# A change to a kernel

A Trainium2 kernel in raw Bass. Each change is traced through the code before it is run; then its result is given, and at the end why.

## The inputs

From the reference program:

~~~python
kernel_name = 'mk_flamingo_gated_d2_seqx_r4_fdd3f1'
~~~

The reference program's inputs, by name, type and shape:

~~~text
x: float32 [32, 128, 256]
ctx_1024: float32 [32, 128, 256]
mask_BxS2_ik0: int32 [32, 128]
g_xattn: float32 [2]
g_ffn: float32 [2]
L0_xattn_Wq: float32 [256, 256]
L0_xattn_bq: float32 [256]
L0_xattn_Wk: float32 [256, 256]
L0_xattn_bk: float32 [256]
L0_xattn_Wv: float32 [256, 256]
L0_xattn_bv: float32 [256]
L0_xattn_Wo: float32 [256, 256]
L0_xattn_bo: float32 [256]
L0_ffn_Wr: float32 [256, 8]
L0_ffn_br: float32 [8]
L0_ffn_W_up: float32 [4, 256, 682]
L0_ffn_b_up: float32 [4, 682]
L0_ffn_W_down: float32 [8, 682, 256]
L0_ffn_b_down: float32 [8, 256]
L1_xattn_w_sim: float32 [768]
L1_xattn_b_sim: float32 [1]
L1_xattn_W_qv: float32 [1024, 256]
L1_xattn_b_qv: float32 [256]
L1_ffn_wg: float32 [256, 8]
L1_ffn_W: float32 [8, 256, 256]
L1_ffn_b: float32 [8, 256]
~~~

## The kernel

This version passes the check below. Parts that the changes do not touch are left out, as marked.

~~~python
import numpy as np
import concourse.bass as bass
from concourse import mybir
from contextlib import ExitStack
F32 = mybir.dt.float32
BF16 = mybir.dt.bfloat16
I32 = mybir.dt.int32
ALU = mybir.AluOpType
ACT = mybir.ActivationFunctionType
AX = mybir.AxisListType
REDUCE_MAX = bass.bass_isa.ReduceOp.max
P = 128
BATCHES, SEQ, D = 32, 128, 256
TOKENS = BATCHES * SEQ
# ... lines 15 to 17 left out
HALVES = D // P
HEADS, HD = 16, 16
EXPERTS = 8
TILES = TOKENS // P
SLOTW = 32
WIDE = D + EXPERTS
CAP = TOKENS // EXPERTS
# ... lines 25 to 28 left out
class Semaphores:
    def __init__(self, nc):
        self.nc, self.made = nc, []
    def __enter__(self):
        return self
    def new(self, name):
        self.made.append(self.nc.alloc_semaphore(name))
        return self.made[-1]
    def __exit__(self, *exc):
        if exc[0] is None:
            self.nc.clear_and_free_semaphores(self.made)
            self.nc.all_engine_barrier()
# ... lines 41 to 60 left out
def steps(engine, emit, tail):
    for k in range(4):
        emit(Step(0, k))
    with engine.Fori(1, TILES // 4 - 1) as base:
        for k in range(4):
            emit(Step(base, k))
    for k in range(4 + tail):
        emit(Step(TILES // 4 - 1, k))
# ... lines 69 to 73 left out
TOK_T = TOKENS // P
def front(nc, S, T):
# ... lines 76 to 78 left out
    with ExitStack() as ctx:
        sb = lambda n, s, d=F32: ctx.enter_context(nc.sbuf_tensor(n, s, d))
        two = lambda n, s, d=F32: [sb(f"{n}{i}", s, d) for i in range(2)]
        sem = ctx.enter_context(Semaphores(nc)).new
        ident, ident_b, x1 = S["ident"], S["ident_b"], S["x1"]
# ... lines 84 to 92 left out
        c_in, xn = two("c_in", [P, QUAD, D]), two("xn", [P, QUAD, D])
# ... lines 94 to 97 left out
        v_all = sb("v_all", [P, TILES, D])
# ... lines 99 to 106 left out
        attn, attnT = sb("attn", [P, D]), sb("attnT", [P, HALVES, P])
        vareps1 = two("b_vareps", [P, QUAD])
        stats1 = two("b_stats", [P, 6])
        ps = [ctx.enter_context(nc.psum_tensor(f"pb{i}", [P, 512], F32)) for i in range(8)]
        ps_s, ps_st, ps_ctx, ps_ctxT = ps[0:2], ps[2:4], ps[4], ps[5]
        ps_aT, ps_nmT = ps[6][:, 0:D], ps[6][0:2 * HEADS, D:D + P // 2].bitcast(BF16)
        ps_o = ps[7][:, 0:WIDE]
        ps_xq, ps_v, ps_ck = ps[2:4], ps[4:6], ps[6:8]
        ps_lgT, ps_lg = ps[0][:, 0:P], ps[1][:, 0:P]
        ps_mid, ps_key, ps_ext = ps[1][:, 0:EXPERTS], ps[1][:, 0:2 * BATCHES], ps[1][:, 0:3 * EXPERTS]
        mask_in, gates_in, made, tanh_s, chain, added_s, mask_out, key_ps, key_s = (sem("pa_" + n) for n in (
            "mask_in", "gates_in", "made", "tanh", "chain", "added", "mask_out", "key_ps", "key"))
        wk_in, wq_in, wv_in, wr_in, wo_in, filled_s = (sem("pa_" + n) for n in ("wk", "wq", "wv", "wr", "wo", "filled"))
        x_in_s, c_in_s = [sem(f"pa_x{i}") for i in range(4)], [sem(f"pa_c{i}") for i in range(2)]
        spread_s, cT_out = sem("pa_spread"), [sem(f"pa_cT_out{i}") for i in range(2)]
        (stats_s, mom0_s, ve_s, rstd_s, std_s, xn_s, ct_ps, xt_ps, ct_s, xt_s, k_ps, q_ps, v_ps, hik_s, hiq_s, lok_s, loq_s, v_s,
         mid_ps, mid_s, lgT_ps, lgT_s, lg_ps, lg_s, many_s, ext_ps, ext_s, thbo_s) = (sem("pa_" + n) for n in (
            "stats", "mom0", "ve", "rstd", "std", "xn", "ct_ps", "xt_ps", "ct", "xt", "k_ps", "q_ps", "v_ps", "hik", "hiq", "lok",
            "loq", "v", "mid_ps", "mid", "lgT_ps", "lgT", "lg_ps", "lg", "many", "ext_ps", "ext", "thbo"))
        k_out, q_out = ([sem(f"pa_{n}_out{i}") for i in range(2)] for n in ("k", "q"))
        ones_in = sem("pb_ones")
        ve1_s, rstd1_s = sem("pb_ve"), sem("pb_rstd")
# ... lines 129 to 137 stand in the diff
        is_tile = lambda t: 0 <= t < TILES
        END = TILES + 3
        of_tile = lambda t: slice(t % QUAD * P, (t % QUAD + 1) * P)
        of_quad = lambda q: slice(q * QUAD, (q + 1) * QUAD)
        dma16 = lambda q: 16 * (q // 2 + 1)
        def rows_of(stack, t, h, n):
            base = h // PAIRS * HALF
            return stack[t // QUAD % 3][base:base + n, h % PAIRS, of_tile(t)]
        @block.sync
        def _(sp):
# ... lines 148 to 155 left out
            def load_x(q):
                sp.dma_start(x1[:, of_quad(q), 0:D], x_t[:, of_quad(q), :]).then_inc(x_in_s[q % 4], 16)
# ... lines 158 to 180 left out
            def load_keys(q, half):
# ... lines 182 to 188 left out
                sp.dma_start(ks[q % 3][at + 3 * HD:at + ROWS, :, :], T["mask_row"][q * QT:(q + 1) * QT].unsqueeze(0).unsqueeze(0).broadcast_to(
# ... lines 190 to 241 left out
            for s in range(0, END):
# ... lines 243 to 250 left out
                        sp.dma_start(qs[2][r:r + 1, :, :], qs[0][r:r + 1, :, :]).then_inc(ones_in, 16)
                        sp.dma_start(ks[2][r + 1:r + 3, :, :], ks[0][r + 1:r + 3, :, :]).then_inc(ones_in, 16)
                q = s // QUAD + 2
                if q < QUADS:
                    if s % QUAD in (0, 2):
                        load_queries(q, s % QUAD // 2)
                    if s % QUAD in (1, 3):
                        load_keys(q, s % QUAD // 2)
                t = s - 2
                if is_tile(t) and t % 2:
# ... lines 261 to 267 stand in the diff
        def _(pool):
            G = nc.gpsimd
            G.memset(ident[:], 0.0).then_inc(made, 1)
            G.memset(ident_b[:], 0.0).then_inc(made, 1)
            G.memset(S["minus_half"][:], -0.5).then_inc(made, 1)
            G.memset(S["eps"][:], LN_EPS).then_inc(made, 1)
            pool.wait_ge(made, 4)
            for m in (ident, ident_b):
                G.affine_select(out=m[:], in_=m[:], compare_op=ALU.not_equal, fill=1.0, base=0,
                                pattern=[[-1, P]], channel_multiplier=1).then_inc(made, 1)
# ... lines 278 to 285 left out
            def deviations(q):
# ... lines 287 to 292 left out
                if q >= 2:
                    pool.wait_ge(xn_s, q - 1)
# ... lines 295 to 299 left out
            def widen(t):
# ... lines 301 to 303 left out
                G.tensor_tensor(v_wide[t % 2][:, :, 0:HD], v_all[:, t, :].rearrange("p (h d) -> p h d", h=HEADS),
                                S["zero"][:, 0:D].rearrange("p (h d) -> p h d", h=HEADS), ALU.add).then_inc(vw_s, 1)
# ... lines 306 to 313 left out
            def add_bias(t):
                pool.wait_ge(lg_s, t // QUAD + 1)
                pool.wait_ge(xn_s, t // QUAD + 1)
                G.tensor_tensor(x1[:, t, :], x1[:, t, :], bo[:], ALU.add).then_inc(xb_s, 1)
            def deviations1(q):
                pool.wait_ge(mom_s, (q + 1) * QUAD)
# ... lines 320 to 347 left out
        def _(dve):
# ... lines 349 to 373 left out
            def statistics(q):
# ... lines 375 to 377 left out
                for t in range(QUAD):
                    V.bn_stats(stats[:, t, :], x1[:, q * QUAD + t, 0:D]).then_inc(stats_s, 1)
                settle(nc, S, dve, stats_s, QUAD * (q + 1))
                if q >= 2:
                    dve.wait_ge(xn_s, q - 1)
# ... lines 383 to 386 left out
            def norm(q):
                dve.wait_ge(rstd_s, q + 1)
                dve.wait_ge(mom0_s, q + 1)
                if q >= 2:
                    dve.wait_ge(xt_ps, q - 1)
                for t in range(QUAD):
                    ins = V.tensor_scalar(xn[q % 2][:, t, :], x1[:, q * QUAD + t, 0:D], moments[q % 2][:, t, 0:1], rstd[q % 2][:, t:t + 1],
                                          ALU.subtract, ALU.mult)
                ins.then_inc(xn_s, 1)
# ... lines 396 to 400 left out
            def x_logits(q):
                dve.wait_ge(lg_ps, q + 1)
                dve.wait_ge(std_s, q + 1)
                V.tensor_tensor(x1[:, of_quad(q), D:WIDE], ps_lg.rearrange("p (t c) -> p t c", c=SLOTW)[:, :, 0:EXPERTS],
                                std[q % 2][:].unsqueeze(2).broadcast_to([P, QUAD, EXPERTS]), ALU.mult).then_inc(lg_s, 1)
            def values(q, j):
                dve.wait_ge(v_ps, 2 * q + j + 1)
                V.tensor_tensor(v_all[:, q * QUAD + 2 * j:q * QUAD + 2 * j + 2, :], ps_v[j][:].rearrange("p (a d) -> p a d", a=2),
                                bias_v[:].unsqueeze(1).broadcast_to([P, 2, D]), ALU.add).then_inc(v_s, 1)
# ... lines 410 to 417 left out
            def normalise(t):
# ... lines 419 to 424 left out
                if t >= 1:
                    dve.wait_ge(aT_ps, t)
                V.tensor_tensor(attn[:].rearrange("p (h d) -> p h d", h=HEADS), heads[:, :, 0:HD],
                                inv_sum[:].unsqueeze(2).broadcast_to([P, HEADS, HD]), ALU.mult).then_inc(attn_s, 1)
            def residual(t):
                dve.wait_ge(o_ps, t + 1)
                dve.wait_ge(xb_s, t + 1)
                V.scalar_tensor_tensor(x1[:, t, :], ps_o, S["tanh_g"][:, 0:1], x1[:, t, :], ALU.mult, ALU.add).then_inc(x1_s, 1)
            def statistics1(t):
                dve.wait_ge(x1_s, t + 1)
                if t >= 2:
                    dve.wait_ge(mom_s, t - 1)
                V.bn_stats(stats1[t % 2][:], x1[:, t, 0:D]).then_inc(st1_s, 1)
            def moments1(t):
                dve.wait_ge(st1_s, t + 1)
                V.bn_aggr(S["moments"][:, t, :], stats1[t % 2][:]).then_inc(mom_s, 1)
# ... lines 441 to 446 left out
            for q in range(QUADS - 1):
# ... lines 448 to 454 left out
                if q == 1:
                    key_columns()
                    dve.wait_ge(wo_in, 80)
                    V.tensor_copy(bo_many[:], bo_col[:].unsqueeze(2).broadcast_to([P, HALVES, P])).then_inc(many_s, 1)
# ... lines 459 to 500 left out
        def _(act):
            A = nc.scalar
            def turned_keys(q):
# ... lines 504 to 507 left out
                for h in range(HALVES):
                    A.activation(cT[q % 2][:, h, :], ps_ck[h][:], ACT.Copy).then_inc(ct_s, 1)
            def turned_queries(q):
# ... lines 511 to 513 left out
                for h in range(HALVES):
                    A.activation(xT[q % 2][:, h, :], ps_xq[h][:], ACT.Copy).then_inc(xt_s, 1)
            def high_parts(q, j, h):
# ... lines 517 to 520 left out
                A.activation(parts[q % 2][:, j, h, 0, :], bank[h][:], ACT.Identity, bias=bias_qk[:, j, h:h + 1]).then_inc(hi_s, 1)
            def logits_turned(q):
# ... lines 523 to 525 left out
                A.activation(lgT[:], ps_lgT, ACT.Copy).then_inc(lgT_s, 1)
            def max_out(t):
# ... lines 528 to 530 left out
                A.activation(nmT[t % 2][:], ps_nmT, ACT.Copy).then_inc(nmT_s, 1)
            def exponentials(t, u):
# ... lines 533 to 535 left out
                for b in range(2):
                    A.activation(probs[2 * u + b][:], ps_st[b][:].rearrange("p (h q) -> p h q", h=4), ACT.Exp,
                                 bias=key_cols[:, 1, t:t + 1], scale=key_cols[:, 0, t:t + 1]).then_inc(exp_s, 1)
# ... lines 539 to 564 left out
            for s in range(0, END):
                t = s - 1
                if is_tile(t):
# ... lines 568 to 570 left out
                    A.activation(ctxT[:], ps_ctx[:], ACT.Copy).then_inc(ctxT_s, 1)
# ... lines 572 to 578 left out
                if is_tile(t):
                    act.wait_ge(aT_ps, t + 1)
                    if t >= 1:
                        act.wait_ge(o_ps, t)
                    A.activation(attnT[:], ps_aT.rearrange("p (h t) -> p h t", h=HALVES), ACT.Copy).then_inc(aT_s, 1)
# ... lines 584 to 799 left out
    def __init__(self, on_sync, on_gpsimd, on_scalar, on_vector, on_tensor, first_weights=None, clear_slots=None, small_loads=None, bulk_loads=None,
                 tables_on_gpsimd=None, tables_on_vector=None, tables_on_tensor=None, idx_s=None, rows_out=None, cleared_s=None, found_a=None,
                 added=None, all_added=None, sent_s=None, stored_s=None):
        self.on_sync, self.on_gpsimd, self.on_scalar, self.on_vector, self.on_tensor = on_sync, on_gpsimd, on_scalar, on_vector, on_tensor
        self.first_weights, self.clear_slots, self.small_loads, self.bulk_loads = first_weights, clear_slots, small_loads, bulk_loads
        self.tables_on_gpsimd, self.tables_on_vector, self.tables_on_tensor = tables_on_gpsimd, tables_on_vector, tables_on_tensor
        self.idx_s, self.rows_out, self.cleared_s, self.found_a = idx_s, rows_out, cleared_s, found_a
        self.added, self.all_added, self.sent_s, self.stored_s = added, all_added, sent_s, stored_s
def route_stage(nc, S, T, sem, sb, ps):
    E, TT, N = EXPERTS, TOK_T, EXPERTS * TOK_T
# ... lines 810 to 836 left out
    place_i, place, place_half = sb("place_i", [P, CAP // P], I32), sb("place", [P, CAP // P]), sb("place_half", [P, CAP // P])
# ... lines 838 to 853 left out
    cleared_s, reach_s, sel_s = sem("pc_cleared"), sem("pc_reach"), sem("pc_sel")
    moves_s, split_s, base_s, cnta_s, end_s, ways_s = (sem("pc_" + n) for n in ("moves", "split", "base", "cnta", "end", "ways"))
    candidates = lambda i: i + 4 if i < HIGH else i + 7
    shift_s, lg_s, idx_s = (sem("pc_" + n) for n in ("shift", "lg", "idx"))
# ... lines 858 to 862 left out
    def clear_slots(sp):
        sp.dma_start(T["slots"].rearrange("(t p) d -> p t d", p=P),
                     S["zero"][:].unsqueeze(1).broadcast_to([P, TOKENS // P, ROW1])).then_inc(cleared_s, 16)
    def on_gpsimd(pool):
# ... lines 867 to 875 left out
        for c in range(3):
            nc.gpsimd.memset(limit[:, c:c + 1], (CAP - 0.5, CAP - 0.5, 2.0 * CAP - TOKENS - 1.0)[c]).then_inc(ways_s, 1)
# ... lines 878 to 889 left out
    def on_scalar(act):
# ... lines 891 to 893 left out
        nc.scalar.activation(keys[:], ps_k[:, 0:2 * P], ACT.Copy).then_inc(key_s, 1)
# ... lines 895 to 905 left out
        nc.scalar.activation(riseT[:], ps_rise[:, 0:2 * P].rearrange("p (g k) -> p g k", g=2), ACT.Copy).then_inc(riseT_s, 1)
# ... lines 907 to 914 left out
    def on_vector(dve):
        V = nc.vector
        V.tensor_tensor(logits[:], S["x1"][:, :, D:WIDE], affine[:, :, 0:1].broadcast_to([P, TT, E]), ALU.mult).then_inc(lg_s, 1)
        dve.wait_ge(lg_s, 1)
        V.tensor_tensor(logits[:], logits[:], S["br"][:].unsqueeze(1).broadcast_to([P, TT, E]), ALU.add).then_inc(lg_s, 1)
# ... lines 920 to 924 left out
        V.tensor_tensor(ex[:], lg, tmax[:].unsqueeze(2).broadcast_to([P, TT, E]), ALU.subtract).then_inc(sub_s, 1)
# ... lines 926 to 930 left out
        V.tensor_tensor(score[:], ex[:], tsum[:].unsqueeze(2).broadcast_to([P, TT, E]), ALU.mult).then_inc(sc_s, 1)
# ... lines 932 to 938 left out
        V.tensor_copy(place[:], place_i[:]).then_inc(bit_s, 1)
        dve.wait_ge(bit_s, 6)
        V.tensor_scalar(place_half[:], place[:], 0.5, None, ALU.add).then_inc(bit_s, 1)
        dve.wait_ge(ways_s, 11)
        V.tensor_tensor(moves[:], bit_f[:].unsqueeze(2).unsqueeze(3).broadcast_to([P, ROUNDS, 2, 4]),
                        ways[:].unsqueeze(1).broadcast_to([P, ROUNDS, 2, 4]), ALU.mult).then_inc(moves_s, 1)
# ... lines 945 to 986 left out
        V.tensor_scalar(part[:], high[:], found[:], float(1 << 2 * LOW), ALU.subtract, ALU.mult).then_inc(split_s, 1)
# ... lines 988 to 1002 left out
        V.tensor_copy(thr_row[:], thr[0:E, :].bitcast(F32).broadcast_to([E, P])).then_inc(row_s, 1)
# ... lines 1004 to 1022 left out
        V.tensor_tensor(rank[:], rank[:], n_above[:].unsqueeze(2).broadcast_to([P, E, TT]), ALU.add).then_inc(rank_s, 1)
# ... lines 1024 to 1044 left out
        V.tensor_tensor(behind[:], scan[:].unsqueeze(2).broadcast_to([P, E, CAP // P, TT]),
                        place[:].unsqueeze(1).unsqueeze(3).broadcast_to([P, E, CAP // P, TT]), ALU.is_le).then_inc(tiles_s, 1)
# ... lines 1047 to 1058 left out
        V.tensor_scalar(tiles[:], tiles[:], float(P), None, ALU.mult).then_inc(tiles_s, 1)
# ... lines 1060 to 1063 left out
        V.tensor_tensor(S["idx"][:], tiles[:], inside[:], ALU.add).then_inc(idx_s, 1)
    def on_tensor(pe):
        pe.wait_ge(sc_s, 1)
        for j in range(2):
            ins = nc.tensor.transpose(ps_k[:, j * P:(j + 1) * P], score[:, j * SEG:(j + 1) * SEG, :].rearrange("p t e -> p (t e)"),
                                      S["ident"][:])
        ins.then_inc(keyT_s, 1)
        pe.wait_ge(bit_s, 6)
        for i in range(ROUNDS):
            pe.wait_ge(cnta_s, i + 1)
            pe.wait_ge(cnt_s, 2 * i + 2)
            if i >= 1:
                pe.wait_ge(reach_s, i)
            nc.tensor.matmul(ps_n[:, 0:3], same[:], count[i % 2][:], start=True, stop=True).then_inc(tot_s, 1)
        pe.wait_ge(row_s, 1)
        nc.tensor.transpose(ps_t[:, 0:E], thr_row[:], S["ident"][0:E, 0:E]).then_inc(thrT_s, 1)
        pe.wait_ge(cmp_s, 2)
        pe.wait_ge(tab_s, 5)
        pe.wait_ge(thrb_s, 1)
        flat = lambda m: m[:].rearrange("p e t -> p (e t)")
        nc.tensor.matmul(ps_t[:, N:2 * N], S["ones_b"][:], flat(above), start=True, stop=True)
        running_count(nc, flat(equal), S["before"], S["ones_b"], ps_c).then_inc(cnt1_s, 1)
        pe.wait_ge(ch_s, 1)
        pe.wait_ge(sel_s, 2)
        running_count(nc, flat(chosen), upto, S["ones_b"], ps_i).then_inc(cnt2_s, 1)
        halves = lambda m, g: m[:, 4 * g:4 * g + 4, :].rearrange("p e t -> p (e t)")
        pe.wait_ge(start_s, 1)
        for g in range(2):
            ins = nc.tensor.transpose(ps_start[:, g * P:(g + 1) * P], halves(start, g), S["ident"][:])
        ins.then_inc(startT_ps, 1)
        pe.wait_ge(rise_s, 2)
        for g in range(2):
            ins = nc.tensor.transpose(ps_rise[:, g * P:(g + 1) * P], halves(rise, g), S["ident"][:])
        ins.then_inc(riseT_ps, 1)
        pe.wait_ge(riseT_s, 1)
        for g in range(2):
            pe.wait_ge(step_s, g + 1)
            for c in range(CAP // P):
                for e in range(4 * g, 4 * g + 4):
                    rows = slice(e % 4 * TT, (e % 4 + 1) * TT)
                    ins = nc.tensor.matmul(ps[e][:, c * P:(c + 1) * P], reach[rows, g, c * P:(c + 1) * P], riseT[rows, g, :],
                                           start=True, stop=True)
            ins.then_inc(look_ps, 4)
    return Stage(on_sync, on_gpsimd, on_scalar, on_vector, on_tensor, clear_slots=clear_slots, idx_s=idx_s, rows_out=out_s, cleared_s=cleared_s, found_a=found_a)
def expert_choice_stage(nc, S, T, sem, sb, ps, route):
    MT = -(-FFN // P)
    LAST = FFN - (MT - 1) * P
    ST = CAP // P
    two = lambda n, s, d=F32: [sb(f"{n}{i}", s, d) for i in range(2)]
    ident = S["ident"]
    rows, gate = two("rows", [P, ST, ROW0]), two("gate", [P, ST])
    xg, gT = two("xg", [P, ST, D]), two("gT", [P, HALVES, CAP])
    w_up, b_up, w_dn = S["w_up"], S["b_up"], S["w_dn"]
    mid = [[sb(f"mid{i}_{m}", [P, CAP if m < MT - 1 else CAP // 2]) for m in range(MT)] for i in range(2)]
    y = two("y", [P, ST, D])
    ps_t, ps_y, ps_u = ps[0:2], ps[2:4], ps[4:8]
    rows_in = [[sem(f"pd_rows{i}_{c}") for c in range(ST)] for i in range(2)]
    up_in, b_in, dn_in = ([sem(f"pd_{n}{i}") for i in range(2)] for n in ("up", "b_in", "dn"))
    xg_s = sem("pd_xg")
    added, one_s, t_ps, gT_s, gate_s, u_ps, mid_s, y_ps, y_s = (sem("pd_" + n) for n in (
        "added", "one", "t_ps", "gT", "gate", "u_ps", "mid", "y_ps", "y"))
# ... lines 1125 to 1141 left out
    def expert(sp, e):
        i = e % 2
        if e >= 2:
            sp.wait_ge(y_ps, (e - 1) * ST)
# ... lines 1146 to 1163 left out
    def on_gpsimd(pool):
        def gather(e):
            if e >= 2:
                pool.wait_ge(xg_s, (e - 1) * ST)
                pool.wait_ge(gate_s, e - 1)
            for c in range(ST):
                pool.indirect_dma_start(
                    out=rows[e % 2][:, c, :], out_offset=None, in_=T["rows0"],
                    in_offset=bass.IndirectOffsetOnAxis(ap=S["idx"][:, e, c:c + 1], axis=0)).then_inc(rows_in[e % 2][c], 16)
        def add(e):
            for j, c in enumerate(ORDER):
                pool.wait_ge(y_s, e * ST + j + 1)
                if e and j == 0:
                    pool.wait_ge(added, e * 16 * ST)
                pool.indirect_dma_start(
                    out=T["resid"], out_offset=bass.IndirectOffsetOnAxis(ap=S["idx"][:, e, c:c + 1], axis=0),
# ... lines 1180 to 1185 stand in the diff
            if e + 2 < EXPERTS:
                gather(e + 2)
            add(e)
    def on_vector(dve):
        for i in range(2):
            nc.vector.memset(mid[i][MT - 1][:], 1.0).then_inc(one_s, 1)
        def normalise(e):
            i = e % 2
            if e >= 2:
                dve.wait_ge(t_ps, e - 1)
            for c in range(ST):
                dve.wait_ge(rows_in[i][c], 16 * (e // 2 + 1))
                nc.vector.tensor_scalar(xg[i][:, c, :], rows[i][:, c, 0:D], rows[i][:, c, WIDE:WIDE + 1], rows[i][:, c, WIDE + 1:WIDE + 2],
                                        ALU.mult, ALU.add).then_inc(xg_s, 1)
        def prepare(e):
            i = e % 2
            dve.wait_ge(t_ps, e + 1)
# ... lines 1203 to 1205 left out
            if e >= 2:
                dve.wait_ge(y_s, (e - 1) * ST)
            nc.vector.tensor_scalar(gate[i][:], rows[i][:, :, D + e], S["tanh_g"][:, 2:3], None, ALU.mult).then_inc(gate_s, 1)
# ... lines 1209 to 1211 left out
        for e in range(EXPERTS):
# ... lines 1213 to 1217 left out
            for j, c in enumerate(ORDER):
                dve.wait_ge(y_ps, e * ST + j + 1)
                if e >= 2 and j == 0:
                    dve.wait_ge(added, (e - 1) * 16 * ST)
                nc.vector.tensor_scalar(y[e % 2][:, c, :], here(c), gate[e % 2][:, c:c + 1], None, ALU.mult).then_inc(y_s, 1)
    def on_scalar(act):
        act.wait_ge(one_s, 2)
        for e in range(EXPERTS):
            i = e % 2
            act.wait_ge(t_ps, e + 1)
            if e >= 2:
                act.wait_ge(u_ps, (e - 1) * MT)
            nc.scalar.activation(gT[i][:, 0, :], ps_t[0][:], ACT.Copy).then_inc(gT_s, 1)
            act.wait_ge(b_in[e // 2 % 2], 48 * (e // 4 + 1))
            for m in range(MT):
                n, k = width(m), e * MT + m
                act.wait_ge(u_ps, k + 1)
                if e >= 2 and m == 0:
                    act.wait_ge(y_ps, (e - 1) * ST)
                if m < MT - 1:
                    nc.scalar.activation(mid[i][m][:], ps_u[k % 4][:], ACT.Silu, bias=b_up[e // 2 % 2][:, m:m + 1]).then_inc(mid_s, 1)
                else:
                    for c in (0, 2):
                        at = half_of(c, n)
                        nc.scalar.activation(mid[i][m][at, :], ps_u[k % 4][at, 0:CAP // 2], ACT.Silu,
                                             bias=b_up[e // 2 % 2][at, m:m + 1]).then_inc(mid_s, 1)
    def on_tensor(pe):
        def turn(e):
            if e >= 1:
                pe.wait_ge(gT_s, e * 2)
            if e >= 2:
                pe.wait_ge(y_s, (e - 1) * ST)
            for c in range(ST):
                pe.wait_ge(xg_s, e * ST + c + 1)
                for h in range(HALVES):
                    ins = nc.tensor.transpose(ps_t[h][:, c * P:(c + 1) * P], xg[e % 2][:, c, h * P:(h + 1) * P], ident[:])
            ins.then_inc(t_ps, 1)
# ... lines 1255 to 1270 left out
        def down(e):
            pe.wait_ge(dn_in[e % 2], 80 * (e // 2 + 1))
            pe.wait_ge(mid_s, mid_at((e + 1) * MT - 1))
            for pair in (0, 1):
                if pair == 0 and e:
                    pe.wait_ge(y_s, (e - 1) * ST + 2)
                if pair == 1:
                    pe.wait_ge(gT_s, min(e + 2, EXPERTS) * 2)
                    if e:
                        pe.wait_ge(y_s, e * ST)
# ... lines 1281 to 1284 left out
                for c in (pair, pair + 2):
# ... lines 1286 to 1288 left out
                    ins.then_inc(y_ps, 1)
# ... lines 1290 to 1295 left out
    return Stage(on_sync, on_gpsimd, on_scalar, on_vector, on_tensor, first_weights=first_weights, added=added, all_added=EXPERTS * 16 * ST)
ROW1 = D + 4
DROPPED = 2 * TOKENS
def bidirectional_stage(nc, S, T, sem, sb, ps, route, ffn):
    E = EXPERTS
    two = lambda n, s, d=F32: [sb(f"{n}{i}", s, d) for i in range(2)]
    ident = S["ident"]
# ... lines 1303 to 1314 left out
    a_w, a_n, aT = two("a_w", [P, QUAD, P]), sb("a_n", [P, QUAD, P]), sb("d_aT", [P, QUAD, P])
# ... lines 1316 to 1320 left out
    xb = two("dxb", [P, QUAD, D])
    x3T = sb("d_x3T", [P, HALVES, QT])
    rows = S["x1"][:, :, 0:ROW1]
    lgT, lgs = sb("r_lgT", [P, P]), sb("r_lgs", [P, QUAD, E])
    prob, first = sb("r_prob", [P, QUAD, E]), sb("r_first", [P, QUAD, E])
# ... lines 1326 to 1328 left out
    rank, kept, place = sb("r_rank", [P, QUAD, E]), sb("r_kept", [P, QUAD, E]), sb("r_place", [P, QUAD, E])
# ... lines 1330 to 1334 left out
    wf_s, w_s, tab_s, mid_ps, mid_s = (sem("pe_" + n) for n in ("wf", "w", "tab", "mid_ps", "mid"))
    x_in_s, c_in_s = [sem(f"pe_xin{i}") for i in range(3)], [sem(f"pe_cin{i}") for i in range(3)]
    (st_s, mom_s, ve_s, rstd_s, shift_s, enc_s, te_ps, encT_s, encW_s, sim_ps, max_s, exp_s, inv_s,
     an_s, at_ps, aT_s, top_s, v_ps, vtop_s, vexp_s, vinv_s, batt_ps, batt_s, hc_ps, hrow_s, hcT_ps, hcol_s, wc_s, hq_ps, hqT_s, ehqT_s,
     xb_s, out_ps, x3_s, st4_s, mom4_s, ve4_s, rstd4_s, x3_ps, x3T_s, lgT_ps, lgT_s, lg_ps, lgs_s, stored_s) = (sem("pe_" + n) for n in (
# ... lines 1340 to 1343 left out
    cT_in = [sem(f"pe_cT{i}") for i in range(2)]
    sub_s, pexp_s, chosen_s, cnt_ps, counted_s, slot_s, dest_s, sent_s, chain, put_chain = (sem("pr_" + n) for n in (
# ... lines 1346 to 1355 left out
    def load_x(sp, q):
        if q >= 3:
            sp.wait_ge(xb_s, q - 2)
# ... lines 1359 to 1380 left out
    def on_sync(sp):
# ... lines 1382 to 1384 left out
        for s in range(QUADS + 1):
# ... lines 1386 to 1390 left out
            if is_quad(u):
                sp.wait_ge(x3_s, 2 * u + 2)
                sp.dma_start(out_t[:, tiles_of(u), :], rows[:, tiles_of(u), 0:D]).then_inc(stored_s, 16)
            if is_quad(s + 3):
                load_c(sp, s + 3)
    def tables_on_gpsimd(pool):
# ... lines 1397 to 1402 left out
        G.iota(tok_i[:], [[-P, TILES]], base=TOKENS, channel_multiplier=-1).then_inc(tab_s, 1)
# ... lines 1404 to 1406 left out
    def on_gpsimd(pool):
        G = nc.gpsimd
        def inverse_deviation(q):
            pool.wait_ge(mom_s, q + 1)
# ... lines 1411 to 1415 left out
        def inverse_deviation4(q):
# ... lines 1417 to 1419 left out
            G.tensor_tensor(rows[:, tiles_of(q), D + 1], vareps4[:], S["minus_half"][:], ALU.pow).then_inc(rstd4_s, 1)
        for s in range(FIRST, LAST):
# ... lines 1422 to 1428 left out
            if is_quad(u):
                pool.wait_ge(dest_s, u + 1)
                pool.wait_ge(route.cleared_s, 16)
                for t in range(u * QUAD, (u + 1) * QUAD):
                    pool.indirect_dma_start(out=T["slots"], out_offset=bass.IndirectOffsetOnAxis(ap=dest[:, t, :], axis=0),
                                            in_=rows[:, t, :], in_offset=None,
                                            bounds_check=TOKENS - 1, oob_is_err=False).then_inc(sent_s, 16)
            if is_quad(s + 2):
                inverse_deviation(s + 2)
            if is_quad(s):
                pool.wait_ge(x_in_s[s % 3], dma16(s))
                if s >= 2:
                    pool.wait_ge(chosen_s, s - 1)
                    pool.wait_ge(x3_s, 2 * (s - 2) + 2)
                G.tensor_tensor(xb[s % 2][:], x_in[s % 3][:], over_d(b_qv[:]), ALU.add).then_inc(xb_s, 1)
    def tables_on_vector(dve):
        V = nc.vector
        dve.wait_ge(tab_s, 7)
# ... lines 1447 to 1452 stand in the diff
        dve.wait_ge(mid_ps, 1)
        for h in range(HALVES):
            V.scalar_tensor_tensor(wg_wide[:, h, 0:E], ps_m[:, 0:E], -1.0 / D, wg[:, h, :], ALU.mult, ALU.add).then_inc(mid_s, 1)
    def on_vector(dve):
        V = nc.vector
        LINKS = 6
        over_e = lambda m: m[:].unsqueeze(2).broadcast_to([P, QUAD, E])
        flat = lambda m: m[:].rearrange("p t e -> p (t e)")
        counts = lambda i: ps_cnt[:, i * QUAD * E:(i + 1) * QUAD * E].rearrange("p (t e) -> p t e", e=E)
# ... lines 1462 to 1464 left out
        def row_max(q):
# ... lines 1466 to 1470 left out
            V.tensor_scalar(top_wide[:], neg_max[q % 2][:].unsqueeze(2).broadcast_to([P, QUAD, SLOTW]), b_sim[:], None,
                            ALU.subtract).then_inc(top_s, 1)
        def scaled_logits(u):
            dve.wait_ge(lg_ps, u + 1)
            dve.wait_ge(rstd4_s, u + 1)
            V.tensor_tensor(lgs[:], ps_lg.rearrange("p (t c) -> p t c", c=SLOTW)[:, :, 0:E],
                            rows[:, tiles_of(u), D + 1].unsqueeze(2).broadcast_to([P, QUAD, E]), ALU.mult).then_inc(lgs_s, 1)
# ... lines 1478 to 1498 left out
        def residual(q, j):
            dve.wait_ge(out_ps, 2 * q + j + 1)
            dve.wait_ge(xb_s, q + 1)
            pair = slice(q * QUAD + 2 * j, q * QUAD + 2 * j + 2)
            V.scalar_tensor_tensor(rows[:, pair, 0:D], ps_o[j][:].rearrange("p (t d) -> p t d", d=D), S["tanh_g"][:, 1:2],
                                   xb[q % 2][:, 2 * j:2 * j + 2, :], ALU.mult, ALU.add).then_inc(x3_s, 1)
            dve.wait_ge(x3_s, 2 * q + j + 1)
            for t in (2 * j, 2 * j + 1):
                V.bn_stats(stats4[:, t, :], rows[:, q * QUAD + t, 0:D]).then_inc(st4_s, 1)
        def moments_of_result(q):
# ... lines 1509 to 1513 left out
            V.tensor_copy(rows[:, tiles_of(q), D], moments4[q % 2][:, :, 0])
        def statistics(q):
# ... lines 1516 to 1521 left out
            ins.then_inc(mom_s, 1)
        def shifts(q):
            dve.wait_ge(rstd_s, q + 1)
            dve.wait_ge(mom_s, q + 1)
# ... lines 1526 to 1546 left out
        def choose(u):
            V.tensor_tensor(first[:], lgs[:], over_e(tmax), ALU.is_equal).then_inc(chain, 1)
# ... lines 1549 to 1551 left out
            V.tensor_tensor(chosen[:], first[:], over_e(best), ALU.is_equal).then_inc(chosen_s, 1)
# ... lines 1553 to 1556 left out
        def put(u):
            dve.wait_ge(cnt_ps, u + 1)
            V.tensor_tensor(rank[:], counts(0), seen[:].unsqueeze(1).broadcast_to([P, QUAD, E]), ALU.add).then_inc(counted_s, 1)
# ... lines 1560 to 1565 left out
            V.tensor_tensor(place[:], place[:], kept[:], ALU.mult).then_inc(put_chain, 1)
            dve.wait_ge(put_chain, 2 * u + 2)
            V.tensor_reduce(slot[:], place[:], AX.X, ALU.add).then_inc(slot_s, 1)
            dve.wait_ge(slot_s, u + 1)
            V.tensor_scalar(dest[:, tiles_of(u), 0], slot[:], float(DROPPED), None, ALU.add).then_inc(dest_s, 1)
# ... lines 1571 to 1608 left out
    def on_scalar(act):
# ... lines 1610 to 1618 left out
        for s in range(FIRST, LAST):
# ... lines 1620 to 1627 left out
            if is_quad(u):
# ... lines 1629 to 1631 left out
                for h in range(HALVES):
                    A.activation(x3T[:, h, :], ps_x3[h][:], ACT.Copy).then_inc(x3T_s, 1)
            if is_quad(s):
# ... lines 1635 to 1637 left out
                for t in range(QUAD):
                    A.activation(a_n[:, t, :], a_w[s % 2][:, t, :], ACT.Copy, scale=inv[:, t:t + 1]).then_inc(an_s, 1)
            if is_quad(s + 1):
                normalise(s + 1)
            if is_quad(s):
# ... lines 1643 to 1645 left out
                A.activation(v_exp[:], ps_v, ACT.Exp, bias=v_top[:], accum_out=v_sum[:]).then_inc(vexp_s, 1)
            if is_quad(u):
# ... lines 1648 to 1650 left out
                A.activation(lgT[:], ps_lgT, ACT.Copy).then_inc(lgT_s, 1)
            if is_quad(s):
# ... lines 1653 to 1655 left out
                A.activation(aT[:], ps_s[:].rearrange("p (t j) -> p t j", t=QUAD), ACT.Copy).then_inc(aT_s, 1)
# ... lines 1657 to 1659 left out
            if is_quad(s + 1):
# ... lines 1661 to 1664 left out
                for h in range(HALVES):
                    A.activation(encW[:, h, :], ps_e[h][:], ACT.Identity, bias=w_sim[:, 1, h:h + 1], scale=w_sim[:, 2, h:h + 1]).then_inc(encW_s, 1)
            if is_quad(s):
# ... lines 1668 to 1670 left out
                for h in range(HALVES):
                    if h == 1:
                        act.wait_ge(ehqT_s, 2 * s + 1)
                    A.activation(hqT[s % 2][:, h, :], ps_hq[h][:], ACT.Copy).then_inc(hqT_s, 1)
            if is_quad(s + 1):
# ... lines 1676 to 1678 left out
                for h in range(HALVES):
                    A.activation(encT[(s + 1) % 2][:, h, :], ps_e[h][:], ACT.Copy).then_inc(encT_s, 1)
# ... lines 1681 to 1689 left out
    def on_tensor(pe):
# ... lines 1691 to 1712 left out
        def logits_back(u):
            pe.wait_ge(lgT_s, u + 1)
            M.transpose(ps_lg, lgT[:], ident[:]).then_inc(lg_ps, 1)
# ... lines 1716 to 1749 left out
        def columns_back(q):
            pe.wait_ge(vexp_s, q + 1)
            M.transpose(ps_batt, v_exp[:], ident[:]).then_inc(batt_ps, 1)
# ... lines 1753 to 1770 left out
        def context_back(q):
            pe.wait_ge(hrow_s, q + 1)
            for h in range(HALVES):
                ins = M.transpose(ps_hcT[:, h * P:(h + 1) * P], hc_row[:, h * P:(h + 1) * P], ident[:])
            ins.then_inc(hcT_ps, 1)
        def turn(q):
            pe.wait_ge(enc_s, QUAD * (q + 1))
            if is_quad(q - 3):
                pe.wait_ge(lgs_s, q - 2)
            for h in range(HALVES):
                for t in range(QUAD):
                    ins = M.transpose(ps_e[h][:, t * P:(t + 1) * P], enc[q % 2][:, t, h * P:(h + 1) * P], ident[:])
            ins.then_inc(te_ps, 1)
        def turn_result(q):
# ... lines 1785 to 1787 left out
            for h in range(HALVES):
                for t in range(QUAD):
                    ins = M.transpose(ps_x3[h][:, t * P:(t + 1) * P], rows[:, q * QUAD + t, h * P:(h + 1) * P], ident[:])
# ... lines 1791 to 1804 left out
        for s in range(FIRST, LAST):
# ... lines 1806 to 1826 left out
            if is_quad(s + 1):
                turn(s + 1)
# ... lines 1829 to 1837 left out
    return Stage(on_sync, on_gpsimd, on_scalar, on_vector, on_tensor, small_loads=small_loads, bulk_loads=bulk_loads,
                 tables_on_gpsimd=tables_on_gpsimd, tables_on_vector=tables_on_vector, tables_on_tensor=tables_on_tensor,
                 sent_s=sent_s, stored_s=stored_s)
def first_choice_stage(nc, S, T, sem, sb, ps, bidir):
    ST = CAP // P
    two = lambda n, s, d=F32: [sb(f"{n}{i}", s, d) for i in range(2)]
    rows, xn = [sb(f"g_rows{i}", [P, ST, ROW1]) for i in range(4)], [sb(f"g_xn{i}", [P, ST, D]) for i in range(3)]
    rT = two("g_rT", [P, HALVES, CAP])
    w, bias = S["w_1"], S["b_1"]
    yb, y, idx = two("g_yb", [P, ST, D]), two("g_y", [P, ST, D]), two("g_idx", [P, ST], I32)
# ... lines 1848 to 1853 stand in the diff
            sp.wait_ge(y_s, (e - 3) * ST)
        sp.dma_start(w[e % 4][:], T["W1"][e].rearrange("(h p) n -> p h n", p=P)).then_inc(w_in[e % 4], 16)
        sp.dma_start(bias[e % 4][:], T["b1"][e].partition_broadcast(P)).then_inc(w_in[e % 4], 16)
    def first_weights(sp):
        for e in range(4):
            weights(sp, e)
    def on_sync(sp):
        sp.wait_ge(bidir.sent_s, 16 * TILES)
# ... lines 1862 to 1868 stand in the diff
            pool.wait_ge(idx_s, e + 1)
            for c in range(ST):
                pool.wait_ge(y_s, e * ST + c + 1)
                pool.indirect_dma_start(out=T["out"], out_offset=bass.IndirectOffsetOnAxis(ap=idx[e % 2][:, c:c + 1], axis=0),
                                        in_=y[e % 2][:, c, :], in_offset=None,
                                        bounds_check=TOKENS - 1, oob_is_err=False).then_inc(sent[e % 2], 16)
# ... lines 1875 to 1945 stand in the diff
            S[name] = ctx.enter_context(nc.sbuf_tensor("k_" + name, shape, dtype))
        keep_one("idx", [P, EXPERTS, CAP // P], I32)
        keep("w_up", 2, [P, HALVES, FFN])
        keep("b_up", 2, [P, MT])
        keep("w_dn", 2, [P, MT, D])
        keep_one("w_f", [P, 4, HALVES, D])
        keep_one("w_sim", [P, 3, HALVES])
        keep_one("w1_wide", [P, HALVES, SLOTW])
        keep_one("b_sim", [P, 1])
# ... lines 1955 to 1964 left out
        keep_one("tok_i", [P, TILES], I32)
# ... lines 1966 to 1968 left out
        ps = [ctx.enter_context(nc.psum_tensor(f"pc{i}", [P, 512], F32)) for i in range(8)]
        with ExitStack() as part:
            sb = lambda n, s, d=F32: part.enter_context(nc.sbuf_tensor(n, s, d))
            route = route_stage(nc, S, T, sem, sb, ps)
            ffn = expert_choice_stage(nc, S, T, sem, sb, ps, route)
        with ExitStack() as part:
            sb = lambda n, s, d=F32: part.enter_context(nc.sbuf_tensor(n, s, d))
            bidir = bidirectional_stage(nc, S, T, sem, sb, ps, route, ffn)
        with ExitStack() as part:
            sb = lambda n, s, d=F32: part.enter_context(nc.sbuf_tensor(n, s, d))
            last = first_choice_stage(nc, S, T, sem, sb, ps, bidir)
        block = ctx.enter_context(nc.Block())
        @block.sync
        def _(sp):
# ... lines 1983 to 1985 left out
            ffn.on_sync(sp, {4: route.clear_slots, 5: bidir.bulk_loads, 6: last.first_weights})
            bidir.on_sync(sp)
            last.on_sync(sp)
        @block.gpsimd
        def _(pool):
# ... lines 1991 to 1994 left out
            last.on_gpsimd(pool)
        @block.scalar
        def _(act):
# ... lines 1998 to 2000 left out
            last.on_scalar(act)
        @block.vector
        def _(dve):
# ... lines 2004 to 2007 left out
            last.on_vector(dve)
        @block.tensor
        def _(pe):
            route.on_tensor(pe)
            bidir.tables_on_tensor(pe)
            ffn.on_tensor(pe)
            bidir.on_tensor(pe)
            last.on_tensor(pe)
def program(nc, T):
    with ExitStack() as ctx:
        def keep(name, shape, dtype=F32):
            return ctx.enter_context(nc.sbuf_tensor("s_" + name, shape, dtype))
        S = {name: keep(name, shape, dtype) for name, shape, dtype in (
            ("ident", [P, P], F32), ("ident_b", [P, P], BF16), ("minus_half", [P, QUAD], F32), ("eps", [P, QUAD], F32), ("spare", [P, 1], F32), ("tanh_g", [P, 4], F32),
            ("zero", [P, ROW1], F32), ("moments", [P, TILES, 2], F32),
# ... lines 2023 to 2028 stand in the diff
    import concourse.bacc as bacc
    from concourse.bass_utils import run_bass_kernel_spmd
    laid = {
        "x": inputs["x"].reshape(TOKENS, D), "ctx": inputs["ctx_1024"].reshape(TOKENS, D), "mask": inputs["mask_BxS2_ik0"],
        "g_xattn": inputs["g_xattn"], "g_ffn": inputs["g_ffn"],
    }
    for name in ("Wq", "bq", "Wk", "bk", "Wv", "bv", "Wo", "bo"):
        laid[name] = inputs["L0_xattn_" + name]
    for name in ("Wr", "br", "W_up", "b_up", "W_down", "b_down"):
# ... lines 2038 to 2046 left out
    for name, a in laid.items():
        a = np.ascontiguousarray(a)
        arrays["in_" + name] = a
        T[name] = nc.dram_tensor("in_" + name, a.shape, mybir.dt.from_np(a.dtype), kind="ExternalInput").ap()
    for name, shape, dtype in (
            ("mask_row", (TOKENS,), BF16), ("ctxT", (D, TOKENS), F32), ("qparts", (2, D, TOKENS), BF16), ("kparts", (2, D, TOKENS), BF16),
            ("resid", (TOKENS, D), F32), ("rows0", (TOKENS, ROW0), F32),
            ("slots", (TOKENS, ROW1), F32)):
        T[name] = nc.dram_tensor("scratch_" + name, shape, dtype, kind="Internal").ap()
    T["out"] = nc.dram_tensor("result", (TOKENS, D), F32, kind="ExternalOutput").ap()
    program(nc, T)
    r = run_bass_kernel_spmd(nc, [arrays], core_ids=[0])
    return r.results[0]["result"].reshape(BATCHES, SEQ, D)
~~~

## The check

Each version is built for the chip and then run in the instruction-level simulator with its race detector on. The run must end, and the outputs must be finite and agree with the reference within bounds. A version can fail by a data race, a semaphore race, a deadlock, NaN or inf, wrong values, a read of memory that it has not written, or a refusal by the build. The simulator fills memory that was never written with NaN and refuses most reads of bytes that still belong to an earlier tile. The race detector takes semaphore waits and drains, with what follows from them, as order. Queue order serves between TensorE's matmuls and transposes, except in the row-tile case below; on another engine it does not order a compute instruction's write after an earlier compute instruction's read, whatever the distance. It also counts as data races, when nothing orders them, two engines on one PSUM bank and 32-partition quadrant, reads included; two matmuls from different row tiles of one tiling mode into one bank and quadrant; and two Pool instructions in which different Q7 cores both read or both write the same 16 partitions, the cores being counted from each operand's start partition. A wait on an engine's compute instruction covers its earlier compute instructions. Most reads of SBUF or PSUM bytes last written under another tensor's name are refused, padding included.

## Change 1, to the kernel above

~~~diff
--- before.py
+++ after.py
@@ -129,9 +129,10 @@
         q_in, k_in = [sem(f"pb_q{i}") for i in range(3)], [sem(f"pb_k{i}") for i in range(3)]
         nm_in = [sem(f"pb_nm{i}") for i in range(2)]
         (s_ps, max_s, nm_hi_s, nm_s, nmT_ps, nmT_s, st_ps, exp_s, av_ps, ctxT_s, ctxT_ps, inv_s, attn_s, aT_ps, aT_s,
-         o_ps, x1_s, st1_s, mom_s, vw_s, xb_s, x1_out) = (sem("pb_" + n) for n in (
+         o_ps, x1_s, st1_s, mom_s, vw_s, xb_s) = (sem("pb_" + n) for n in (
             "s_ps", "max", "nm_hi", "nm", "nmT_ps", "nmT", "st_ps", "exp", "av_ps", "ctxT", "ctxT_ps", "inv",
-            "attn", "aT_ps", "aT", "o_ps", "x1", "st1", "mom", "vw", "xb", "x1out"))
+            "attn", "aT_ps", "aT", "o_ps", "x1", "st1", "mom", "vw", "xb"))
+        x1_out = S["x1_out"]
         block = ctx.enter_context(nc.Block())
         tiled = lambda name: T[name].rearrange("(t p) d -> p t d", p=P)
         x_t, c_t, x1_t, rows_t = tiled("x"), tiled("ctx"), tiled("resid"), tiled("rows0")
@@ -261,7 +262,6 @@
                     sp.wait_ge(x1_s, t + 1)
                     sp.dma_start(x1_t[:, t - 1:t + 1, :], x1[:, t - 1:t + 1, 0:D]).then_inc(x1_out, 16)
                     sp.dma_start(rows_t[:, t - 1:t + 1, 0:D], x1[:, t - 1:t + 1, 0:D]).then_inc(x1_out, 16)
-            sp.wait_ge(x1_out, 16 * TILES)
             for i in range(2):
                 sp.wait_ge(cT_out[i], 16 * QUADS // 2)
         @block.gpsimd
@@ -1180,6 +1180,7 @@
                     in_=y[e % 2][:, c, :], in_offset=None, compute_op=ALU.add).then_inc(added, 16)
         pool.wait_ge(route.idx_s, 1)
         pool.wait_ge(route.rows_out, 32)
+        pool.wait_ge(S["x1_out"], 16 * TILES)
         gather(0)
         gather(1)
         for e in range(EXPERTS):
@@ -1447,6 +1448,7 @@
         V.tensor_copy(rev[:], rev_i[:])
         V.tensor_copy(base[:], base_i[:])
         V.memset(seen[:], 0.0)
+        dve.wait_ge(S["x1_out"], 16 * TILES)
         V.tensor_copy(rows[:, :, D + 3], tok_i[:])
         dve.wait_ge(w_s, 64)
         V.tensor_copy(w1_wide[:], w_sim[:, 0, :].unsqueeze(2).broadcast_to([P, HALVES, SLOTW])).then_inc(mid_s, 1)
@@ -1848,6 +1850,7 @@
     sent = [sem(f"pg_sent{i}") for i in range(2)]
     in_s, w_in = ([sem(f"pg_{n}{i}") for i in range(4)] for n in ("in", "w"))
     xn_s, t_ps, rT_s, y_ps, yb_s, y_s, idx_s = (sem("pg_" + n) for n in ("xn", "t_ps", "rT", "y_ps", "yb", "y", "idx"))
+    in_at = lambda e, j: 16 * (e // 4 + 1) + (16 * j if e == 0 else 16 if e % 4 == 0 else 0)
     slots_t = T["slots"].rearrange("(c p) d -> p c d", p=P)
     def weights(sp, e):
         if e >= 4:
@@ -1862,7 +1865,11 @@
         for e in range(EXPERTS):
             if e >= 4:
                 weights(sp, e)
-            sp.dma_start(rows[e % 4][:], slots_t[:, e * ST:(e + 1) * ST, :]).then_inc(in_s[e % 4], 16)
+            if e == 0:
+                for j in range(2):
+                    sp.dma_start(rows[0][:, 2 * j:2 * j + 2, :], slots_t[:, 2 * j:2 * j + 2, :]).then_inc(in_s[0], 16)
+            else:
+                sp.dma_start(rows[e % 4][:], slots_t[:, e * ST:(e + 1) * ST, :]).then_inc(in_s[e % 4], 16)
     def on_gpsimd(pool):
         pool.wait_ge(bidir.stored_s, 16 * QUADS)
         for e in range(EXPERTS):
@@ -1875,71 +1882,92 @@
         for par in range(2):
             pool.wait_ge(sent[par], 16 * ST * EXPERTS // 2)
     def on_scalar(act):
-        def emit(e, par, first, last):
-            for h in range(HALVES):
-                act.wait_ge(t_ps, e + 1)
-                if not first:
-                    act.wait_ge(y_ps, (e - 1) * 2)
-                nc.scalar.activation(rT[par][:, h, :], ps[par * 2 + h][:], ACT.Copy).then_inc(rT_s, 1)
         for e in range(EXPERTS):
-            emit(e, e % 2, e < 2, e == EXPERTS - 1)
+            for j in range(2):
+                act.wait_ge(t_ps, 2 * e + j + 1)
+                if e >= 2:
+                    act.wait_ge(y_ps, (e - 2) * ST + 2 * j + 2)
+                nc.scalar.activation(rT[e % 2][:, :, 2 * j * P:2 * (j + 1) * P], ps[e % 2 * 2 + j][:].rearrange("p (h t) -> p h t", h=HALVES),
+                                     ACT.Copy).then_inc(rT_s, 1)
     def on_vector(dve):
         def norm(e):
-            dve.wait_ge(in_s[e % 4], 16 * (e // 4 + 1))
             if e >= 3:
-                dve.wait_ge(t_ps, e - 2)
+                dve.wait_ge(t_ps, 2 * (e - 2))
             for c in range(ST):
+                if c % 2 == 0:
+                    dve.wait_ge(in_s[e % 4], in_at(e, c // 2))
                 nc.vector.tensor_scalar(xn[e % 3][:, c, :], rows[e % 4][:, c, 0:D], rows[e % 4][:, c, D:D + 1], rows[e % 4][:, c, D + 1:D + 2],
                                         ALU.subtract, ALU.mult).then_inc(xn_s, 1)
-        def emit(e, par, first, last):
+        def index(e):
+            if e >= 2:
+                dve.wait_ge(sent[e % 2], 16 * (e // 2) * ST)
+            nc.vector.tensor_scalar(idx[e % 2][:], rows[e % 4][:, :, D + 3], -1.0, float(TOKENS), ALU.mult, ALU.add).then_inc(idx_s, 1)
+        def result(e, c):
+            nc.vector.scalar_tensor_tensor(y[e % 2][:, c, :], yb[e % 2][:, c, :], rows[e % 4][:, c, D + 2:D + 3],
+                                           rows[e % 4][:, c, 0:D], ALU.mult, ALU.add).then_inc(y_s, 1)
+        def chunk(e, c):
+            dve.wait_ge(w_in[e % 4], 32 * (e // 4 + 1))
+            dve.wait_ge(y_ps, e * ST + c + 1)
+            nc.vector.tensor_tensor(yb[e % 2][:, c, :], ps[4 + e % 2 * 2 + c // 2][:, c % 2 * D:(c % 2 + 1) * D], bias[e % 4][:], ALU.add).then_inc(yb_s, 1)
+            dve.wait_ge(yb_s, e * ST + c + 1)
+            result(e, c)
+        def pair(e, j):
+            dve.wait_ge(w_in[e % 4], 32 * (e // 4 + 1))
+            dve.wait_ge(y_ps, e * ST + 2 * j + 2)
+            nc.vector.tensor_tensor(yb[e % 2][:, 2 * j:2 * j + 2, :], ps[4 + e % 2 * 2 + j][:].rearrange("p (c d) -> p c d", c=2),
+                                    bias[e % 4][:].unsqueeze(1).broadcast_to([P, 2, D]), ALU.add).then_inc(yb_s, 2)
+            dve.wait_ge(yb_s, e * ST + 2 * j + 2)
+            for c in (2 * j, 2 * j + 1):
+                result(e, c)
+        norm(0)
+        index(0)
+        norm(1)
+        for e in range(EXPERTS):
+            if e == 0:
+                chunk(0, 0)
+                chunk(0, 1)
+            else:
+                pair(e, 0)
             if e + 2 < EXPERTS:
                 norm(e + 2)
-            if not first:
-                dve.wait_ge(sent[par], 16 * (e // 2) * ST)
-            nc.vector.tensor_scalar(idx[par][:], rows[e % 4][:, :, D + 3], -1.0, float(TOKENS), ALU.mult, ALU.add).then_inc(idx_s, 1)
-            dve.wait_ge(w_in[e % 4], 32 * (e // 4 + 1))
-            for j in range(2):
-                dve.wait_ge(y_ps, e * 2 + (j + 1))
-                nc.vector.tensor_tensor(yb[par][:, 2 * j:2 * j + 2, :], ps[4 + par * 2 + j][:].rearrange("p (c d) -> p c d", c=2),
-                                        bias[e % 4][:].unsqueeze(1).broadcast_to([P, 2, D]), ALU.add).then_inc(yb_s, 1)
-                dve.wait_ge(yb_s, e * 2 + (j + 1))
+            pair(e, 1)
+            if e + 1 < EXPERTS:
+                index(e + 1)
+    def on_tensor(pe):
+        def turn(e, j):
+            pe.wait_ge(xn_s, e * ST + 2 * j + 2)
+            if e >= 2:
+                pe.wait_ge(rT_s, 2 * (e - 2) + j + 1)
+            for h in range(HALVES):
                 for c in (2 * j, 2 * j + 1):
-                    nc.vector.scalar_tensor_tensor(y[par][:, c, :], yb[par][:, c, :], rows[e % 4][:, c, D + 2:D + 3],
-                                                   rows[e % 4][:, c, 0:D], ALU.mult, ALU.add).then_inc(y_s, 1)
-        norm(0)
-        norm(1)
+                    ins = nc.tensor.transpose(ps[e % 2 * 2 + j][:, (2 * h + c % 2) * P:(2 * h + c % 2 + 1) * P], xn[e % 3][:, c, h * P:(h + 1) * P],
+                                              S["ident"][:])
+            ins.then_inc(t_ps, 1)
+        def pair(e, j):
+            pe.wait_ge(rT_s, 2 * e + j + 1)
+            if j == 0:
+                pe.wait_ge(w_in[e % 4], 32 * (e // 4 + 1))
+            if e >= 2:
+                pe.wait_ge(yb_s, (e - 2) * ST + 2 * j + 2)
+            for c in (2 * j, 2 * j + 1):
+                for h in range(HALVES):
+                    ins = nc.tensor.matmul(ps[4 + e % 2 * 2 + j][:, c % 2 * D:(c % 2 + 1) * D], rT[e % 2][:, h, c * P:(c + 1) * P],
+                                           w[e % 4][:, h, :], start=(h == 0), stop=(h == HALVES - 1))
+                ins.then_inc(y_ps, 1)
+        turn(0, 0)
+        turn(0, 1)
         for e in range(EXPERTS):
-            emit(e, e % 2, e < 2, e == EXPERTS - 1)
-    def on_tensor(pe):
-        def turn(e, par, first):
-            pe.wait_ge(xn_s, (e + 1) * ST)
-            if not first:
-                pe.wait_ge(rT_s, (e - 1) * 2)
-            for h in range(HALVES):
-                for c in range(ST):
-                    ins = nc.tensor.transpose(ps[par * 2 + h][:, c * P:(c + 1) * P], xn[e % 3][:, c, h * P:(h + 1) * P], S["ident"][:])
-            ins.then_inc(t_ps, 1)
-        def emit(e, par, first, last):
-            if not last:
-                turn(e + 1, 1 - par, first and par == 0)
-            pe.wait_ge(rT_s, (e + 1) * 2)
-            pe.wait_ge(w_in[e % 4], 32 * (e // 4 + 1))
-            if not first:
-                pe.wait_ge(yb_s, (e - 1) * 2)
-            for c in range(ST):
-                for h in range(HALVES):
-                    ins = nc.tensor.matmul(ps[4 + par * 2 + c // 2][:, c % 2 * D:(c % 2 + 1) * D], rT[par][:, h, c * P:(c + 1) * P],
-                                           w[e % 4][:, h, :], start=(h == 0), stop=(h == HALVES - 1))
-                if c % 2:
-                    ins.then_inc(y_ps, 1)
-        turn(0, 0, True)
-        for e in range(EXPERTS):
-            emit(e, e % 2, e < 2, e == EXPERTS - 1)
+            pair(e, 0)
+            if e + 1 < EXPERTS:
+                turn(e + 1, 0)
+            pair(e, 1)
+            if e + 1 < EXPERTS:
+                turn(e + 1, 1)
     return Stage(on_sync, on_gpsimd, on_scalar, on_vector, on_tensor, first_weights=first_weights)
 def behind_attention(nc, S, T):
     MT = -(-FFN // P)
     with ExitStack() as ctx:
-        sem = ctx.enter_context(Semaphores(nc)).new
+        sem = S["sem"]
         def keep(name, count, shape, dtype=F32):
             S[name] = [ctx.enter_context(nc.sbuf_tensor(f"k_{name}{i}", shape, dtype)) for i in range(count)]
         def keep_one(name, shape, dtype=F32):
@@ -2023,6 +2051,8 @@
             ("br", [P, EXPERTS], F32), ("affine", [P, TILES, 2], F32), ("ones_b", [P, P], BF16), ("before", [P, P], BF16),
             ("keep", [P, EXPERTS, TILES], F32))}
         S["x1"] = keep("x1", [P, TILES, WIDE])
+        S["sem"] = ctx.enter_context(Semaphores(nc)).new
+        S["x1_out"] = S["sem"]("x1_out")
         front(nc, S, T)
         behind_attention(nc, S, T)
 def kernel(**inputs):
~~~

### Trace

1. The hunks in order.
- Front, names: `x1_out` leaves the `pb_` tuple and becomes `S["x1_out"]`.
- Front, SP: `sp.wait_ge(x1_out, 16 * TILES)` is removed. It guarded the DMAs that read `x1` and write `resid` and `rows0`.
- Expert stage, Pool: the same wait is added before `gather(0)`.
- Bidirectional tables, DVE: the same wait is added before the write of `rows[:, :, D + 3]`, which lies in `x1`.
- First-choice names: `in_at` gives thresholds on `in_s`.
- First-choice SP: expert 0's rows load as two DMAs, both on `in_s[0]`.
- First-choice compute: ACT, DVE and PE are rewritten over `ps[0:8]`, `rT`, `xn`, `yb`, `y`, `idx`, with counts `t_ps`, `rT_s`, `y_ps`, `yb_s`, `y_s`.
- `behind_attention` and `program`: one `Semaphores` object moves out to `program`.

2. Is `x1_out` counted correctly? The stores run for odd t, 16 of the 32 tiles, two DMAs of 16 each: 16*2*16 = 512 = `16 * TILES`. Both new waits ask for the full total, so partial counts do not matter. The semaphore is not in front's `made` list, so front's clear does not touch it. `S["x1_out"]` is set before `front(nc, S, T)`. The final clear comes when `program`'s stack unwinds, after `behind_attention` has closed its Block; Pool and DVE have waited for all 512 by then. This closes.

3. What can now meet the late DMAs? They read `x1[..., 0:D]`, which is held by `program` and not freed with front's buffers. The printed writer of those columns is bidirectional `residual` on DVE. The tables' wait comes earlier on DVE if the tables run before `on_vector`; the calls (lines 2004 to 2007) are left out. In DRAM, `rows0` is read by `gather` and `resid` changed by `add`, both on Pool behind the new wait. Route's own `rows0` writes are left out. The DMAs were issued before the Block began, so neither wait can block for ever. Nothing printed fails here.

4. Is one more semaphore too many? The printed names of the later stages come to under the 256 on the core, of which some are reserved, with some lists left out. No fault follows.

5. Expert 0's load. SP runs:
`sp.dma_start(rows[0][:, 2 * j:2 * j + 2, :], slots_t[:, 2 * j:2 * j + 2, :]).then_inc(in_s[0], 16)` for j = 0, 1, with no wait between them. `in_at(0, 0)` = 16*(0+1)+0 = 16 and `in_at(0, 1)` = 32. For e = 4 it gives 32+16 = 48, which agrees with 16+16+16. For e = 1 it gives 16 and for e = 5 it gives 32. The totals are right.

6. Does `dve.wait_ge(in_s[0], 16)` mean that the first half landed? Both DMAs are in flight on one semaphore. The Trainium skill's DMA page says that such a DMA counts up to 16 SDMA engines that finish independently, that completion is not FIFO per issuing engine, and that two DMAs in flight on one semaphore let the second's early completions fill the first's count. So 16 can be reached with, for example, 10 increments of j = 0 and 6 of j = 1. Both DMAs are issued by SP, but queue order does not order their completion.
`norm(0)` at c = 0 then reads `rows[0][:, 0, 0:D]` and its statistics columns, with nothing else ordering that read after DMA j = 0. The wait can be met by different increments: a semaphore race on the first wait of the new DVE code.
Does another wait close it? `bidir.sent_s` orders the slots before the loads, not the loads against each other. DVE waits for nothing else before c = 0. The suspicion stands.

7. Contrast with the other loads. `w_in[e % 4]` takes two DMAs but is waited at 32 per expert, the full sum. `in_s[1..3]` carry one DMA at a time, since expert e+4's weights and rows come after `sp.wait_ge(y_s, (e - 3) * ST)`. `rows_in` in the expert stage has one semaphore per chunk. Only `in_s[0]` at 16 is a partial wait over two open DMAs.

8. Transposes. `turn(0, 0)` waits `xn_s` 2 and writes four 128-column blocks of `ps[0]`, ordered h then c%2. ACT reads the bank as `"p (h t)"` into `rT[0][:, :, 0:256]`; the layouts agree. For e = 2, PE waits `rT_s` 1 or 2 before reusing banks 0 or 1, and ACT waits `y_ps` 2 or 4 before reusing `rT[0]`. For e = 7, `turn` waits `rT_s` 11 or 12. `xn[e % 3]` at e = 3 waits `t_ps` 2, after both turns of expert 0. These close.

9. Results. `pair(0, 0)` on PE writes c = 0 to `ps[4][:, 0:256]` and increments `y_ps` to 1, then goes on to c = 1 in `ps[4][:, 256:512]`, incrementing to 2. No PE wait stands between the chunks. DVE runs `chunk(0, 0)`: it waits `y_ps` 1, then reads `ps[4 + e % 2 * 2 + c // 2][:, c % 2 * D:(c % 2 + 1) * D]`, that is `ps[4][:, 0:256]`. Are these ordered? The read comes after matmul c = 0 only; matmul c = 1 writes the same bank and all four quadrants at any time. The Trainium skill's PSUM page says that different columns of one bank and quadrant still collide. This is a second fault, a data race on bank 4.
For e >= 1, DVE's `pair` waits both chunks (`y_ps` 4e+2 or 4e+4), so the collision is confined to expert 0.

10. Remaining counts. `yb_s` gains 1+1+2 for expert 0 and 2+2 afterwards, 4 per expert, matching PE's `(e - 2) * ST + 2 * j + 2`. `y_s` gains 4 per expert, as Pool and SP expect. `index(2)` after `pair(1, 1)` waits `sent[0]` at 64, the four scatters of expert 0, which precedes reuse of `y[0]` and `idx[0]`.

11. Is there a cycle? DVE does norm(0), index(0), norm(1), chunks of 0, norm(2), pair(0,1). PE needs only `xn_s`, `rT_s`, weights and `yb_s` from two experts back. At e = 2, norm(4) needs rows 4, which SP issues after `y_s` 4, from expert 0. At the end, index(7) waits `sent[1]` at 192, from experts 1, 3 and 5, all past. No deadlock. Each `tensor_tensor` takes one PSUM input, which is legal.

12. Weighing. Two faults stand on every schedule: the partial wait on `in_s[0]` with two DMAs open, and DVE reading bank 4 while PE may write it. The first is met earlier: the first wait of `norm(0)` comes before any transpose, hence before any matmul of this stage. The moved `x1_out` wait appears sound. The forecast is a semaphore race at `in_s[0] >= 16`, with the bank conflict of `chunk(0, 0)` as the next fault should the check accept that wait.

Verdict before the run: it fails with a semaphore race (chance of passing: 3 in 100).

### Result

The version failed with a semaphore race.

~~~text
SemaphoreRace: DVE (I-8333) waits for semaphore $239 pg_in0 >= 16, which can be met by SP (I-5693) (incremented it to 16) and also by SP (I-5694) (incremented it to 32): on hardware the wait may pass after either.
~~~

## Trying a fix

Step 6: DVE I-8333, `norm(0)` waiting `pg_in0` ($239) for 16, can be met by SP I-5693 (j = 0, to 16) or I-5694 (j = 1, to 32). Each half needs its own semaphore. Step 9's bank conflict in `chunk` is mended too.

~~~diff
--- before.py
+++ after.py
@@ -1851,5 +1851,5 @@
     in_s, w_in = ([sem(f"pg_{n}{i}") for i in range(4)] for n in ("in", "w"))
     xn_s, t_ps, rT_s, y_ps, yb_s, y_s, idx_s = (sem("pg_" + n) for n in ("xn", "t_ps", "rT", "y_ps", "yb", "y", "idx"))
-    in_at = lambda e, j: 16 * (e // 4 + 1) + (16 * j if e == 0 else 16 if e % 4 == 0 else 0)
+    in_at = lambda e, j: (S["x1_out"], 16 * TILES + 16) if e == 0 and j == 1 else (in_s[e % 4], 16 * (e // 4 + 1))
     slots_t = T["slots"].rearrange("(c p) d -> p c d", p=P)
     def weights(sp, e):
@@ -1868,5 +1868,5 @@
             if e == 0:
                 for j in range(2):
-                    sp.dma_start(rows[0][:, 2 * j:2 * j + 2, :], slots_t[:, 2 * j:2 * j + 2, :]).then_inc(in_s[0], 16)
+                    sp.dma_start(rows[0][:, 2 * j:2 * j + 2, :], slots_t[:, 2 * j:2 * j + 2, :]).then_inc((in_s[0], S["x1_out"])[j], 16)
             else:
                 sp.dma_start(rows[e % 4][:], slots_t[:, e * ST:(e + 1) * ST, :]).then_inc(in_s[e % 4], 16)
@@ -1896,5 +1896,5 @@
             for c in range(ST):
                 if c % 2 == 0:
-                    dve.wait_ge(in_s[e % 4], in_at(e, c // 2))
+                    dve.wait_ge(*in_at(e, c // 2))
                 nc.vector.tensor_scalar(xn[e % 3][:, c, :], rows[e % 4][:, c, 0:D], rows[e % 4][:, c, D:D + 1], rows[e % 4][:, c, D + 1:D + 2],
                                         ALU.subtract, ALU.mult).then_inc(xn_s, 1)
@@ -1908,5 +1908,5 @@
         def chunk(e, c):
             dve.wait_ge(w_in[e % 4], 32 * (e // 4 + 1))
-            dve.wait_ge(y_ps, e * ST + c + 1)
+            dve.wait_ge(y_ps, e * ST + c // 2 * 2 + 2)
             nc.vector.tensor_tensor(yb[e % 2][:, c, :], ps[4 + e % 2 * 2 + c // 2][:, c % 2 * D:(c % 2 + 1) * D], bias[e % 4][:], ALU.add).then_inc(yb_s, 1)
             dve.wait_ge(yb_s, e * ST + c + 1)
~~~

`in_s[0]` now gets 16 from j = 0 and 32 with expert 4. The other half raises `x1_out` from 512 to 528, after Pool's wait for 512 and SP's wait on `sent_s`, so the earlier waits stay safe and no semaphore is added. `chunk` waits for both matmuls of bank 4; PE needs no DVE result between them, so no cycle. The main risk is a fault resting on left-out lines around the moved stores. Chance of passing: 82 in 100.

The patched version passed the check.

The run confirms that the patched version passes; it was not run on a chip. The patch cures the race. No run tested the `chunk` hunk alone. "needs its own semaphore" is too strong: one wait for 32 would also do. "both matmuls of bank 4" should be both chunks, four matmuls. `chunk(0, 0)` gives up its start before chunk 1. The order after Pool's wait rests on left-out calls.

## Why change 1 failed

The rule is the one that step 6 takes from the DMA page: a partial count cannot tell two DMAs in flight on one semaphore apart.

A chip could read stale values: the page reports partitions read stale in one trn2 test program that had two such DMAs. This kernel on a chip: not run.

Before the change one DMA loaded each expert's rows, waited on at its full count.

The trace in hindsight. The trace's forecast was right. Step 6 decided it, with step 7's contrast of `w_in`. Step 4 rested on left-out lists: the message shows how high the numbers already are at `pg_in0`, and 14 more semaphores are created after it in that stage, so the margin is not shown to be wide; the patched version adds none. Step 3 rested on left-out call lines. Step 9's bank conflict is real by the PSUM page, but the message does not show it; the patched version removes it by a wait for both chunks.

To carry over. When several DMAs are in flight together on one semaphore, the parts of one split load included, check that a wait for any of them asks for the sum of all of them; a wait for one alone needs a semaphore on which no other is in flight together with that one.
